# A change to a kernel

A Trainium2 kernel in raw Bass. Each change is traced through the code before it is run; then its result is given, and at the end why.

## The inputs

From the reference program:

~~~python
kernel_name = 'mk_prb_d1_jaxref_r8_7a434a'
_drawn_inputs = setup_inputs
def setup_inputs(seed: int=0):
    np.random.seed(seed)
    _w = jnp.asarray
    def _L0_attn_setup():
        import jax, jax.numpy as jnp
        import numpy as np
        B, N, D = (8, 128, 512)
        H = 8
        HEAD_DIM = D // H
        E = HEAD_DIM // H
        key = jax.random.key(seed)
        ks = jax.random.split(key, 7)
        s = 0.02
        return {'x': jax.random.normal(ks[0], (B, N, D), dtype=jnp.float32), 'Wqk_w': jax.random.normal(ks[1], (2 * HEAD_DIM, D), dtype=jnp.float32) * s, 'Wqk_b': jnp.zeros((2 * HEAD_DIM,), dtype=jnp.float32), 'Wv_w': jax.random.normal(ks[2], (HEAD_DIM, D), dtype=jnp.float32) * s, 'Wv_b': jnp.zeros((HEAD_DIM,), dtype=jnp.float32), 'Wo_w': jax.random.normal(ks[3], (D, HEAD_DIM), dtype=jnp.float32) * s, 'Wo_b': jnp.zeros((D,), dtype=jnp.float32)}
    _L0_attn_in = _L0_attn_setup()
    def _L0_ffn_setup():
        import jax, jax.numpy as jnp
        import numpy as np
        TOP_K = 2
        key = jax.random.key(seed)
        k0, k1, k2 = jax.random.split(key, 3)
        B, S, D, H, E = (4, 256, 512, 512, 8)
        sc = 1.0 / np.sqrt(D).astype(np.float32)
        x = jax.random.normal(k0, (B, S, D), dtype=jnp.float32)
        W_gate = jax.random.normal(k1, (D, E), dtype=jnp.float32) * sc
        b_gate = jnp.zeros((E,), dtype=jnp.float32)
        W_e = jax.random.normal(k2, (E, D, H), dtype=jnp.float32) * sc
        b_e = jnp.zeros((E, H), dtype=jnp.float32)
        return {'x': x, 'W_gate': W_gate, 'b_gate': b_gate, 'W_e': W_e, 'b_e': b_e}
    _L0_ffn_in = _L0_ffn_setup()
    _d = {'L0_attn_x': _L0_attn_in['x'], 'L0_attn_Wqk_w': _L0_attn_in['Wqk_w'], 'L0_attn_Wqk_b': _L0_attn_in['Wqk_b'], 'L0_attn_Wv_w': _L0_attn_in['Wv_w'], 'L0_attn_Wv_b': _L0_attn_in['Wv_b'], 'L0_attn_Wo_w': _L0_attn_in['Wo_w'], 'L0_attn_Wo_b': _L0_attn_in['Wo_b'], 'L0_ffn_W_gate': _L0_ffn_in['W_gate'], 'L0_ffn_b_gate': _L0_ffn_in['b_gate'], 'L0_ffn_W_e': _L0_ffn_in['W_e'], 'L0_ffn_b_e': _L0_ffn_in['b_e']}
    _x0 = _d['L0_attn_x']
    _d['L0_attn_x'] = jax.random.normal(jax.random.fold_in(jax.random.key(seed), 1), (4, 512, 512), dtype=_x0.dtype)
    del _x0
    return _d
def setup_inputs(seed=0):
    import zlib
    import numpy as np
    out = dict(_drawn_inputs(seed))
    spreads = {'L0_attn_Wqk_b': (0.0, 0.8),
     'L0_attn_Wv_b': (0.0, 0.8),
     'L0_attn_Wo_b': (0.0, 0.1),
     'L0_ffn_b_gate': (0.0, 0.1),
     'L0_ffn_b_e': (0.0, 0.1)}
    factors = {'L0_attn_Wqk_w': 8.0, 'L0_attn_Wv_w': 8.0, 'L0_attn_Wo_w': 8.0}
    for name, (base, spread) in spreads.items():
        noise = np.random.default_rng([zlib.crc32(name.encode()), seed]).standard_normal(out[name].shape)
        drawn = base * np.exp(spread * noise) if base else spread * noise
        out[name] = jnp.asarray(drawn.astype(out[name].dtype))
    for name, factor in factors.items():
        out[name] = (out[name] * factor).astype(out[name].dtype)
    return out
~~~

## The kernel

This version passes the check below. Parts that the changes do not touch are left out, as marked.

~~~python
from contextlib import ExitStack
import concourse.bass as bass
from concourse import mybir
F32 = mybir.dt.float32
F32R = mybir.dt.float32r
BF16 = mybir.dt.bfloat16
I32 = mybir.dt.int32
U32 = mybir.dt.uint32
ALU = mybir.AluOpType
ACT = mybir.ActivationFunctionType
AX = mybir.AxisListType
P = 128
B, N, D = 4, 512, 512
T = B * N
NT = T // P
KC = D // P
H, HE = 8, 8
HD = H * HE
G = 2
HG = H // G
NE, F = 8, 512
# ... lines 22 to 40 stand in the diff
    x_rows = x.rearrange("b n d -> (b n) d")
    out_rows = out.rearrange("b n d -> (b n) d")
    xn_dram = nc.dram_tensor("xn_rows", (T, D), F32).ap()
    y_dram = nc.dram_tensor("expert_rows", (NS * P, F), F32).ap()
    ctx = ExitStack()
    with ctx:
        def sb(name, shape, dt, where=ctx):
            return where.enter_context(nc.sbuf_tensor(name, shape, dt))
        def sem(name):
            return ctx.enter_context(nc.semaphore(name))
        ident = sb("ident", [P, P], F32)
        before = sb("before", [P, P], BF16)
        ones = sb("ones", [P, P], BF16)
        ramp_i = sb("ramp_i", [P, P], I32)
        ramp = sb("ramp", [P, P], F32)
        part_i = sb("part_i", [P, 1], I32)
        part = sb("part", [P, 1], F32)
        lower = sb("lower", [P, NE, NE], F32)
# ... lines 59 to 62 left out
        proj = sb("proj", [P, NT, PW], F32)
        slots_i = sb("slots_i", [P, 2, NT], I32)
        gather_i = sb("gather_i", [P, NS], I32)
# ... lines 66 to 72 left out
        row_max = sb("row_max", [P, 2, H, QT], F32)
        rows_era = ExitStack()
        row_in = sb("row_in", [P, RI, D], F32, rows_era)
        rows_era.close()
        rout = ExitStack()
        top_f = sb("top_f", [P, NT, 8], F32, rout)
        pick = sb("pick", [P, 2, NT, NE], F32, rout)
        mask = sb("mask", [P, NT + 1, NE], BF16, rout)
        place = sb("place", [P, NT + 1, NE], F32, rout)
        tiles_gt = sb("tiles_gt", [P, NE, NT], F32, rout)
        tri = sb("tri", [P, NE, NE], F32, rout)
        ecol = sb("ecol", [P, 4, NE], F32, rout)
        te_cmp = sb("te_cmp", [P, NS, NE], F32, rout)
        te_f = sb("te_f", [P, NS], F32, rout)
        slot_p = sb("slot_p", [P, 2, NT, NE], F32, rout)
# ... lines 88 to 104 stand in the diff
        wp_lo = sb("wp_lo", [P, KC, PW], F32R, sub)
        gate_w = sb("gate_w", [P, KC, NE], F32, sub)
        bias_p = sb("bias_p", [P, PW], F32, sub)
        sub.close()
        lay_0 = sb("lay_0", [P, QT, G * P], F32)
        k_t0 = sb("k_t0", [P, G, N], F32R)
        q_t0 = sb("q_t0", [P, G, N], F32R)
        era = ExitStack()
        bias_e = sb("bias_e", [P, NE, F], F32, era)
        w_split = sb("w_split", [P, NE, 2, KC, F], F32R, era)
        era.close()
        k_head1 = sb("k_head1", [P, H, N], F32R)
        k_head0 = sb("k_head0", [P, H, N], F32R)
        lay_1 = sb("lay_1", [P, QT, G * P], F32)
        lay_2 = sb("lay_2", [P, QT, G * P], F32)
        k_t1 = sb("k_t1", [P, G, N], F32R)
        q_t1 = sb("q_t1", [P, G, N], F32R)
        k_head2 = sb("k_head2", [P, H, N], F32R)
        lay_3 = sb("lay_3", [P, QT, G * P], F32)
        q_t2 = sb("q_t2", [P, G, N], F32R)
        v_ones = sb("v_ones", [P, NT, H, VC], F32)
# ... lines 126 to 133 left out
        lay = [lay_0, lay_1, lay_2, lay_3]
# ... lines 135 to 137 left out
        ps_s = ctx.enter_context(nc.psum_tensor("ps_s", [P, RS, 512], F32))
        ps_t = ctx.enter_context(nc.psum_tensor("ps_t", [P, 2, 512], F32))
        ps_o = ctx.enter_context(nc.psum_tensor("ps_o", [P, 512], F32))
        ps_m = ctx.enter_context(nc.psum_tensor("ps_m", [P, 2, 512], F32))
# ... lines 142 to 144 left out
        pool_step = sem("pool_step")
        dve_step = sem("dve_step")
# ... lines 147 to 166 left out
        hot_ready = sem("hot_ready")
        hot_used = sem("hot_used")
        tokens_found = sem("tokens_found")
        gather_ready = sem("gather_ready")
        rows_in = [sem(f"rows_in{s}") for s in range(RI)]
        rows_turned = sem("rows_turned")
        rows_hi = sem("rows_hi")
        rows_lo = sem("rows_lo")
        y_made = sem("y_made")
        y_biased = sem("y_biased")
# ... lines 177 to 185 stand in the diff
        scores_ready = sem("scores_ready")
        max_done = sem("max_done")
        max_laid = sem("max_laid")
        logits_ready = sem("logits_ready")
        exp_done = sem("exp_done")
# ... lines 191 to 193 left out
        acc_in = [sem(f"acc_in{i}") for i in range(NT)]
        ya_in = [sem(f"ya_in{i}") for i in range(NT)]
        yb_in = [sem(f"yb_in{i}") for i in range(NT)]
        y_relu = sem("y_relu")
        half_bias = sem("half_bias")
# ... lines 199 to 217 stand in the diff
        misc = list(FIRST)
        for n in range(NS):
            misc += tile_jobs(n)
        for b in range(B):
# ... lines 222 to 225 left out
        misc_no = {job: n for n, job in enumerate(misc)}
        def wait_kept(eng, job):
            m = misc_no[job]
            eng.wait_ge(misc_freed[m % 2], m // 2 + 1)
        def wait_filled(eng, job):
            eng.wait_ge(misc_filled, misc_no[job] + 1)
        def score_bank(n):
            if n < H * QT:
                return (ps_s[:, 2, :], ps_o[:])[n % 2]
            return ps_s[:, n % RS, :]
        def unit_scores(b, u):
# ... lines 237 to 242 stand in the diff
            def load_x(i):
                if i >= RI:
                    sp.wait_ge(xn_made, i - RI + 1)
                sp.dma_start(row_in[:, i % RI, :], x_rows[i * P:(i + 1) * P, :]).then_inc(x_in[i % RI], 16)
            load_x(0)
            load_x(1)
            sp.dma_start(row_mid[:, 0, :], wqk).then_inc(weights_in, 16)
            sp.dma_start(row_mid[0:HD, 1, :], wv).then_inc(weights_in, 16)
            wo_src = wo.rearrange("(c p) k -> p c k", p=P)
            wo_dst = row_mid[:, 2, :].rearrange("p (c k) -> p c k", c=KC)
            sp.dma_start(wo_dst[:, :, 0:HD], wo_src).then_inc(weights_in, 16)
            sp.dma_start(wo_dst[:, :, HD:2 * HD], wo_src).then_inc(weights_in, 16)
            sp.dma_start(gate_w[:], wg.rearrange("(c p) e -> p c e", p=P)).then_inc(weights_in, 16)
            def load_w(c):
                if c >= RW:
                    sp.wait_ge(w_lo_made, c - RW + 1)
                e, half = divmod(c, 2)
                src = we[e].rearrange("(c p) h -> p c h", p=P)[:, 2 * half:2 * half + 2, :]
                sp.dma_start(stage[:, c % RW, :, :], src).then_inc(w_in[c % RW], 16)
            for i in range(2, RI):
                load_x(i)
            def row(ap):
                return ap.rearrange("(a d) -> a d", a=1).to_broadcast([P, ap.shape[0]])
            sp.dma_start(bias_p[:, 0:2 * HD], row(bqk)).then_inc(biases_in, 16)
            sp.dma_start(bias_p[:, 2 * HD:3 * HD], row(bv)).then_inc(biases_in, 16)
            sp.dma_start(bias_p[:, 3 * HD:PW], row(bg)).then_inc(biases_in, 16)
            sp.dma_start(bias_o[:], row(bo)).then_inc(biases_in, 16)
            for c in range(RW):
                load_w(c)
            for i in range(NT):
                sp.wait_ge(xn_made, i + 1)
                sp.dma_start(xn_dram[i * P:(i + 1) * P, :], row_mid[:, i % 4, :]).then_inc(xn_out[i % 4], 16)
# ... lines 275 to 278 left out
            sp.wait_ge(projected, NT)
            sp.wait_ge(proj_kept, NT)
            sp.wait_ge(w_lo_made, 2 * NE)
            sp.wait_ge(w_hi_made, 2 * NE)
            sp.dma_start(bias_e[:], be.rearrange("(a e) h -> a e h", a=1).to_broadcast([P, NE, F])).then_inc(bias_e_in, 16)
# ... lines 284 to 290 stand in the diff
                    rows = slice(32 * j, 32 * j + 32)
                    sp.dma_start(k_head[b % 3][rows, g * HG + j, :].bitcast(F32), k_t[b % 2][rows, g, :].bitcast(F32)).then_inc(heads_in[b % 3][g], 16)
# ... lines 293 to 301 stand in the diff
                wait_kept(sp, ("out", i // QT, i % QT))
                sp.dma_start(out_rows[i * P:(i + 1) * P, :], res[:, i % 4, :]).then_inc(res_out[i % 4], 16)
            for g in range(G):
                load_heads(1, g)
            sp.wait_ge(y_made, NS)
            for i in range(QT):
                load_acc(i)
            for g in range(G):
                load_heads(2, g)
            for i in range(QT, NT):
                load_acc(i)
            for g in range(G):
                load_heads(3, g)
            for i in range(NT):
                store(i)
            for s in range(4):
                sp.wait_ge(res_out[s], 16 * NT // 4)
        @block.gpsimd
        def _(pool):
            steps = [0]
            def link(ins):
                steps[0] += 1
                ins.then_inc(pool_step, 1)
                pool.wait_ge(pool_step, steps[0])
            link(pool.memset(ident[:], 0.0))
            pool.affine_select(out=ident[:], in_=ident[:], compare_op=ALU.not_equal, fill=1.0, base=0,
                               pattern=[[-1, P]], channel_multiplier=1).then_inc(consts_ready, 1)
            pool.memset(eps_t[:], EPS).then_inc(consts_ready, 1)
            link(pool.memset(ones[:], 1.0))
            pool.affine_select(out=before[:], in_=ones[:], compare_op=ALU.is_gt, fill=0.0, base=0,
                               pattern=[[1, P]], channel_multiplier=-1).then_inc(consts_ready, 1)
            link(pool.iota(ramp_i[:], pattern=[[1, P]], base=0, channel_multiplier=0))
            pool.tensor_copy(ramp[:], ramp_i[:]).then_inc(consts_ready, 1)
            link(pool.iota(part_i[:], pattern=[[0, 1]], base=0, channel_multiplier=1))
            pool.tensor_copy(part[:], part_i[:]).then_inc(consts_ready, 1)
            link(pool.memset(lower[:], 1.0))
            pool.affine_select(out=lower[:], in_=lower[:], compare_op=ALU.is_gt, fill=0.0, base=0,
                               pattern=[[1, NE], [-1, NE]], channel_multiplier=0).then_inc(consts_ready, 1)
            for c in range(2 * NE):
                e, half = divmod(c, 2)
                pool.wait_ge(w_in[c % RW], 16 * (c // RW + 1))
                pool.wait_ge(w_hi_made, c + 1)
# ... lines 344 to 372 stand in the diff
            pool.wait_ge(gather_ready, 1)
            def gather(n):
                if n >= RI:
                    pool.wait_ge(rows_turned, n - RI + 1)
                pool.indirect_dma_start(row_in[:, n % RI, :], None, xn_dram,
                                        bass.IndirectOffsetOnAxis(ap=gather_i[:, n:n + 1], axis=0)).then_inc(rows_in[n % RI], 16)
# ... lines 379 to 381 left out
            pool.tensor_scalar(bias_o[:], bias_o[:], 0.5, None, ALU.mult).then_inc(half_bias, 1)
            pool.wait_ge(half_bias, 1)
            for n in range(NS):
                pool.wait_ge(y_relu, n + 1)
# ... lines 386 to 416 stand in the diff
                pool.wait_ge(before_it[i], 16)
                pool.indirect_dma_start(acc[:, i, :], None, y_dram,
                                        bass.IndirectOffsetOnAxis(ap=slots_i[:, r, i:i + 1], axis=0),
                                        compute_op=ALU.add).then_inc(landed[i], 16)
            for i in range(NT + 2):
                if i < NT:
# ... lines 423 to 428 stand in the diff
            def split_w(c):
                e, half = divmod(c, 2)
                act.wait_ge(w_in[c % RW], 16 * (c // RW + 1))
                act.activation(w_split[:, e, 0, 2 * half:2 * half + 2, :], stage[:, c % RW, :, :],
# ... lines 433 to 443 left out
            act.activation(wp_hi[:, :, 0:3 * HD], wp_ps, ACT.Copy).then_inc(weights_split, 1)
            act.wait_ge(weights_in, 80)
            act.activation(wp_hi[:, :, 3 * HD:PW], gate_w[:], ACT.Copy).then_inc(weights_split, 1)
            for i in range(NT):
# ... lines 448 to 451 left out
                if i == 1:
                    act.activation(wo_hi[:], ps_s[:, 2, :], ACT.Copy).then_inc(weights_split, 1)
# ... lines 454 to 464 left out
            def rows_high(n):
                act.wait_ge(rows_turned, n + 1)
                if n >= 2:
                    act.wait_ge(y_made, n - 1)
# ... lines 469 to 472 left out
            def keep(kind, b, g):
                m = misc_no[(kind, b, g)]
                act.wait_ge(misc_filled, m + 1)
                if kind == "k":
                    if b >= 2:
                        for part in range(G):
                            act.wait_ge(heads_in[(b - 2) % 3][part], 16 * HG * ((b - 2) // 3 + 1))
# ... lines 480 to 530 left out
        def _(dve):
            steps = [0]
            def link(ins):
                steps[0] += 1
                ins.then_inc(dve_step, 1)
                dve.wait_ge(dve_step, steps[0])
            dve.memset(ps_o[:], 0.0).then_inc(dve_step, 1)
            steps[0] += 1
            def moments(g):
                for i in (2 * g, 2 * g + 1):
                    dve.wait_ge(x_in[i % RI], 16 * (i // RI + 1))
                    dve.bn_stats(stats[:, g % 2, i % 2, :], row_in[:, i % RI, :]).then_inc(dve_step, 1)
                    steps[0] += 1
                for i in (2 * g, 2 * g + 1):
                    dve.wait_ge(dve_step, steps[0] - 1 + i % 2 if i % 2 else steps[0] - 1)
                    dve.bn_aggr(mv[:, i, :], stats[:, g % 2, i % 2, :]).then_inc(dve_step, 1)
                    steps[0] += 1
                dve.wait_ge(dve_step, steps[0])
                ts = slice(2 * g, 2 * g + 2)
                dve.tensor_scalar(small[:, 0, ts], mv[:, ts, 1], EPS, None, ALU.add).then_inc(var_ready, 1)
            def scales(g):
                ts = slice(2 * g, 2 * g + 2)
# ... lines 553 to 560 left out
                dve.scalar_tensor_tensor(out=small[:, 6, ts], in0=mv[:, ts, 0], scalar=-1.0,
                                         in1=small[:, 5, ts], op0=ALU.mult, op1=ALU.mult).then_inc(norm_ready, 1)
            def low(i):
# ... lines 564 to 566 left out
                dve.tensor_tensor(t_lo[:, i % 2, :], ps_t[:, i % 2, :], t_hi[:, i % 2, :].bitcast(F32),
                                  ALU.subtract).then_inc(lo_made, 1)
            def keep_proj(i):
# ... lines 570 to 572 left out
                dve.tensor_tensor(proj[:, i, :], ps_s[:, i % 2, 0:PW], bias_p[:], ALU.add).then_inc(proj_kept, 1)
            def top(i):
# ... lines 575 to 577 left out
                dve.max_index(top_i[:, i, :], top_v[:, i, :], logits).then_inc(dve_step, 1)
# ... lines 579 to 584 left out
            dve.tensor_tensor(wp_lo[:, :, 0:3 * HD], wp_ps, wp_hi[:, :, 0:3 * HD].bitcast(F32), ALU.subtract).then_inc(weights_split, 1)
            dve.tensor_tensor(wp_lo[:, :, 3 * HD:PW], gate_w[:], wp_hi[:, :, 3 * HD:PW].bitcast(F32),
                              ALU.subtract).then_inc(weights_split, 1)
            for i in range(NT):
# ... lines 589 to 591 left out
                if i == 1:
                    dve.wait_ge(weights_split, 5)
                    dve.tensor_tensor(wo_lo[:], ps_s[:, 2, :], wo_hi[:].bitcast(F32), ALU.subtract).then_inc(weights_split, 1)
# ... lines 595 to 602 left out
            dve.wait_ge(dve_step, steps[0])
            link(dve.tensor_copy(top_f[:], top_i[:]))
            dve.wait_ge(consts_ready, 6)
            ramp8 = ramp[:, 0:NE].unsqueeze(1).to_broadcast([P, NT, NE])
            for r in range(2):
                ins = dve.tensor_tensor(pick[:, r], ramp8, top_f[:, :, r:r + 1].to_broadcast([P, NT, NE]), ALU.is_equal)
                ins.then_inc(dve_step, 1)
                steps[0] += 1
# ... lines 611 to 658 stand in the diff
                                  ALU.subtract).then_inc(rows_lo, 1)
            dve.wait_ge(experts_known, 1)
            dve.wait_ge(bias_e_in, 16)
            def maximum(b, h, i):
                n = QT * (H * b + h) + i
                dve.wait_ge(scores_ready, n + 1)
                if b >= 2 and h == 0 and i == 0:
                    dve.wait_ge(max_laid, 2 * (b - 1))
                dve.tensor_reduce(row_max[:, b % 2, h, i:i + 1], score_bank(n), AX.X, ALU.max).then_inc(max_done, 1)
            def lay_max(b, g):
                dve.wait_ge(max_done, QT * (H * b + HG * (g + 1)))
                dve.wait_ge(q_laid, QT * (b + 1))
                mx = row_max[:, b % 2, HG * g:HG * (g + 1), :].rearrange("p h i -> p i h")
                heads = lay[Q_LAY[b]][:].rearrange("p i (h c) -> p i h c", c=32)[:, :, HG * g:HG * (g + 1), :]
                link(dve.tensor_scalar(heads[:, :, :, 0].bitcast(F32R), mx, -1.0, None, ALU.mult))
                dve.scalar_tensor_tensor(out=heads[:, :, :, 1], in0=mx, scalar=-1.0, in1=heads[:, :, :, 0],
                                         op0=ALU.mult, op1=ALU.subtract).then_inc(max_laid, 1)
            for n in range(NS + 1):
                if n < NS:
                    rows_low(n)
                if n >= 1:
                    e = dve.value_load(expert_i[0:1, n - 1:n], min_val=0, max_val=NE - 1)
                    dve.wait_ge(y_made, n)
                    if n > 4:
                        dve.wait_ge(y_out[(n - 1) % 4], 16 * ((n - 1) // 4))
                    dve.tensor_tensor(row_mid[:, (n - 1) % 4, :], ps_s[:, (n - 1) % 2, :], bias_e[:, bass.ds(e, 1), :].rearrange("p a h -> p (a h)"),
                                      ALU.add).then_inc(y_biased, 1)
                    if 0 <= n - ZERO_AT < 4:
                        hs = slice(2 * (n - ZERO_AT), 2 * (n - ZERO_AT) + 2)
                        dve.memset(k_head0[:, hs, :].bitcast(F32), 0.0).then_inc(heads_zero[0], 1)
                    for s in tile_scores(n - 1):
# ... lines 690 to 697 stand in the diff
                sums = ps_m[:, m % 2, :].rearrange("p (i j c) -> p i j c", j=HG, c=32)
                if b >= 1 and g == 0:
                    wait_filled(dve, ("turn", b - 1, 0))
                link(dve.reciprocal(o_inv[:], sums[:, :, :, HE]))
                cs = slice(g * HG * HE, (g + 1) * HG * HE)
                exact = o_exact[:, :, cs].rearrange("p i (j e) -> p i j e", e=HE)
                for i in range(QT - 1):
                    dve.tensor_tensor(exact[:, i], sums[:, i, :, 0:HE], o_inv[:, i, :].unsqueeze(2).to_broadcast([P, HG, HE]), ALU.mult).then_inc(dve_step, 1)
                    steps[0] += 1
                i = QT - 1
                dve.tensor_tensor(exact[:, i], sums[:, i, :, 0:HE], o_inv[:, i, :].unsqueeze(2).to_broadcast([P, HG, HE]), ALU.mult).then_inc(misc_freed[m % 2], 1)
                dve.wait_ge(dve_step, steps[0])
                dve.wait_ge(misc_freed[m % 2], m // 2 + 1)
                link(dve.tensor_copy(o_tok[:, :, cs].bitcast(F32R), o_exact[:, :, cs]))
                dve.tensor_tensor(o_tok[:, :, HD + g * HG * HE:HD + (g + 1) * HG * HE], o_exact[:, :, cs],
                                  o_tok[:, :, cs], ALU.subtract).then_inc(o_laid, 1)
            def result(b, i):
# ... lines 715 to 720 left out
                dve.tensor_tensor(res[:, n % 4, :], ps_m[:, m % 2, :], acc[:, n, :], ALU.add).then_inc(misc_freed[m % 2], 1)
            def serve(jobs):
                for kind, b, g in jobs:
                    if kind == "o":
# ... lines 725 to 731 stand in the diff
                    head = unit_scores(b, u)
                    for half, jobs in enumerate((mid, end)):
                        if head:
                            maximum(head[0], head[1], 2 * half)
                            maximum(head[0], head[1], 2 * half + 1)
                        serve(jobs)
                    if head and head[1] % HG == HG - 1:
                        lay_max(head[0], head[1] // HG)
            serve(LAST)
        @block.tensor
        def _(pe):
            pe.wait_ge(consts_ready, 1)
            pe.wait_ge(weights_in, 80)
            for c in range(KC):
                pe.transpose(ps_m[:, c // 2, (c % 2) * 256:(c % 2) * 256 + P], row_mid[:, 0, c * P:(c + 1) * P], ident[:])
                mm = pe.transpose(ps_m[:, c // 2, (c % 2) * 256 + P:(c % 2) * 256 + P + HD], row_mid[0:HD, 1, c * P:(c + 1) * P],
                                  ident[0:HD, 0:HD])
            mm.then_inc(weights_turned, 1)
            for c in range(KC):
                mm = pe.transpose(ps_s[:, 2, c * P:(c + 1) * P], row_mid[:, 2, c * P:(c + 1) * P], ident[:])
            mm.then_inc(weights_turned, 1)
            def turn(i):
# ... lines 754 to 756 left out
                for c in range(KC):
                    mm = pe.transpose(ps_t[:, i % 2, c * P:(c + 1) * P], row_mid[:, i % 4, c * P:(c + 1) * P], ident[:])
                mm.then_inc(turned, 1)
            def project(i):
# ... lines 761 to 767 left out
                for c in range(KC):
                    ks = slice(c * P, (c + 1) * P)
                    for a, w in ((t_hi, wp_hi), (t_hi, wp_lo), (t_lo, wp_hi)):
                        mm = pe.matmul(ps_s[:, i % 2, 0:PW], a[:, i % 2, ks], w[:, c, :], start=(n == 0), stop=(n == 3 * KC - 1))
                        n += 1
                mm.then_inc(projected, 1)
            for i in range(NT):
                turn(i)
# ... lines 776 to 778 left out
            def fill(kind, b, g):
                m = misc_no[(kind, b, g)]
                if m >= 2:
                    pe.wait_ge(misc_freed[m % 2], m // 2)
                bank = ps_m[:, m % 2, :]
                if kind in ("k", "q", "max"):
                    if kind == "k":
                        pe.wait_ge(k_laid, QT * (b + 1))
                    elif kind == "q":
                        pe.wait_ge(q_laid, QT * (b + 1))
                    else:
                        pe.wait_ge(max_laid, 2 * b + g + 1)
                    src = lay[(K_LAY if kind == "k" else Q_LAY)[b]]
                    for i in range(QT):
                        mm = pe.transpose(bank[:, i * P:(i + 1) * P], src[:, i, g * P:(g + 1) * P], ident[:])
                elif kind == "o":
                    pe.wait_ge(o_kept, 2 * b + g + 1)
                    for i in range(QT):
                        mm = pe.transpose(bank[:, i * P:(i + 1) * P], o_sum[:, g, i * P:(i + 1) * P], ident[:])
                elif kind == "turn":
                    pe.wait_ge(o_laid, 2 * b + 2)
                    for i in range(QT):
                        mm = pe.transpose(bank[:, i * P:(i + 1) * P], o_tok[:, i, :], ident[:])
                else:
                    wait_kept(pe, ("turn", b, 0))
                    ts = slice(g * P, (g + 1) * P)
                    pe.matmul(bank, o_t[:, ts], wo_hi[:], start=True, stop=False)
                    mm = pe.matmul(bank, o_t[:, ts], wo_lo[:], start=False, stop=True)
                mm.then_inc(misc_filled, 1)
            def scores(b, h, i):
                n = QT * (H * b + h) + i
# ... lines 810 to 812 left out
                if H * QT <= n < H * QT + RS:
                    pe.wait_ge(max_done, H * QT)
                elif n >= RS:
                    pe.wait_ge(max_done, n + 1 - (RS if n >= H * QT else 2))
# ... lines 817 to 829 left out
            def values(b, u):
# ... lines 831 to 833 left out
                pe.wait_ge(v_laid, b + 2)
                if n == 0:
                    pe.wait_ge(max_done, H * QT)
                if kt == 0 and n > 0:
                    pe.wait_ge(o_kept, 2 * b + g)
                for j in range(HG):
                    mm = pe.matmul(ps_o[32 * j:32 * j + VC, :], v_ones[:, QT * b + kt, g * HG + j, :], probs[:, n % 2, j, :],
                                   start=(kt == 0), stop=(kt == QT - 1))
                mm.then_inc(pv_done, 1)
            pe.wait_ge(mask_ready, 2)
            counts = ps_s[:, 0, 0:(NT + 1) * NE].rearrange("p (i e) -> p i e", e=NE)
            pe.matmul(counts[:, :, :], before[:], mask[:, :, :], start=True, stop=False)
            for i in range(NT):
                later = NT - i
# ... lines 848 to 864 stand in the diff
                    pe.wait_ge(rows_lo, n - 1)
                for c in range(KC):
                    mm = pe.transpose(ps_t[:, n % 2, c * P:(c + 1) * P], row_in[:, n % RI, c * P:(c + 1) * P], ident[:])
                mm.then_inc(rows_turned, 1)
            pe.wait_ge(experts_known, 1)
            pe.wait_ge(w_hi_made, 2 * NE)
            pe.wait_ge(w_lo_made, 2 * NE)
            turn_rows(0)
            for n in range(NS):
                e = pe.value_load(expert_i[0:1, n:n + 1], min_val=0, max_val=NE - 1)
                if n + 1 < NS:
# ... lines 876 to 881 left out
                for c in range(KC):
                    ks = slice(c * P, (c + 1) * P)
                    for a, w in ((t_hi, 0), (t_hi, 1), (t_lo, 0)):
                        rhs = w_split[:, bass.ds(e, 1), w, c, :].rearrange("p a h -> p (a h)")
                        mm = pe.matmul(ps_s[:, n % 2, :], a[:, n % 2, ks], rhs, start=(k == 0), stop=(k == 3 * KC - 1))
                        k += 1
                mm.then_inc(y_made, 1)
# ... lines 889 to 892 left out
            pe.wait_ge(y_biased, NS)
            pe.wait_ge(rows_lo, NS)
# ... lines 895 to 932 left out
~~~

## The check

Each version is built for the chip and then run in the instruction-level simulator with its race detector on. The run must end, and the outputs must be finite and agree with the reference within bounds. A version can fail by a data race, a semaphore race, a deadlock, NaN or inf, wrong values, a read of memory that it has not written, or a refusal by the build. The simulator fills memory that was never written with NaN and refuses most reads of bytes that still belong to an earlier tile.

## Change 1, to the kernel above

~~~diff
--- before.py
+++ after.py
@@ -22,19 +22,21 @@
 PW = 3 * HD + NE
 QT = N // P
 NS = (2 * T + NE * (P - 1)) // P
+NSE = NS + NS % 2
 NC = 2 * NT
 EPS = 1e-5
 VC = HE + 1
 RI = 6
 RW = 5
 RS = 3
-K_LAY, Q_LAY = (0, 2, 0, 0), (0, 1, 2, 3)
+K_LAY, Q_LAY = (0, 2, 3, 0), (0, 1, 2, 3)
 FREE_0, FREE_1 = NT, 2 * NT
 ZERO_AT = FREE_0 + 1
-COPY_AT = ZERO_AT + 3
-SCORES_AT = COPY_AT + 1
+COPY_AT = ZERO_AT, ZERO_AT + 2
+SCORES_AT = ZERO_AT + 4
 MAX_AT = SCORES_AT + HG * QT // 2 + 1
-K_AT, Q_AT = FREE_1 + 2, FREE_1 + 4
+LAY_AT = FREE_1 + 1
+K_AT, Q_AT = LAY_AT + QT - 1, LAY_AT + QT
 assert SCORES_AT + H * QT // 2 <= NS and Q_AT < NS - 1
 LAG = 2
 def attention_and_experts(nc, x, wqk, bqk, wv, bv, wo, bo, wg, bg, we, be, out):
@@ -88,17 +90,16 @@
         slot_f = sb("slot_f", [P, 2, NT], F32, rout)
         slot_r = sb("slot_r", [P, 2, 2, NT], I32, rout)
         slot_q = sb("slot_q", [P, 2, NC], F32, rout)
-        hot_tile = sb("hot_tile", [P, NC, NS], BF16, rout)
-        tok_f = sb("tok_f", [P, 2, NS], F32, rout)
+        token_f = sb("token_f", [P, NT], F32, rout)
         rout.close()
         sb("row_in_place", [P, RI, D], F32)
         turned_era = ExitStack()
         t_hi = sb("t_hi", [P, 2, D], F32R, turned_era)
         t_lo = sb("t_lo", [P, 2, D], F32R, turned_era)
         turned_era.close()
-        hot_row = sb("hot_row", [P, 2, 4, P], BF16)
-        hot_val = sb("hot_val", [P, NC, 2, NS], BF16)
-        sb("hot_gap", [P, 4 * D - NC * NS - 4 * P], F32)
+        hot_row = sb("hot_row", [P, 3, 4, P], F32R)
+        hot_val = sb("hot_val", [P, 3, 4, NSE], F32R)
+        sb("hot_gap", [P, 4 * D - 12 * P - 12 * NSE], F32)
         sub = ExitStack()
         stage = sb("stage", [P, RW, 2, F], F32, sub)
         wp_hi = sb("wp_hi", [P, KC, PW], F32R, sub)
@@ -177,9 +178,11 @@
         y_done = sem("y_done")
         y_out = [sem(f"y_out{s}") for s in range(4)]
         heads_zero = [sem(f"heads_zero{s}") for s in range(3)]
+        pair_zero = sem("pair_zero")
         k_laid = sem("k_laid")
         q_laid = sem("q_laid")
         v_laid = sem("v_laid")
+        lay_zero = sem("lay_zero")
         misc_filled = sem("misc_filled")
         misc_freed = [sem("misc_freed0"), sem("misc_freed1")]
         heads_in = [[sem(f"heads_in{s}_{g}") for g in range(G)] for s in range(3)]
@@ -199,19 +202,18 @@
         exp_table = sem("exp_table")
         res_out = [sem(f"res_out{s}") for s in range(4)]
         def misc_plan(b, u):
-            plan = {0: ([], [("k", b + 2, 0)]),
-                    1: ([("o", b - 1, 1)], [("k", b + 2, 1)]),
-                    2: ([("q", b + 2, 0)], [("max", b, 1)] if b >= 1 else []),
-                    3: ([("turn", b - 1, 0)], [("q", b + 2, 1)]),
+            plan = {0: ([], []),
+                    1: ([("o", b - 1, 1)], [("max", 0, 1)] if b == 0 else []),
+                    2: ([("k", b + 2, 0)], [("max", b, 1)] if b >= 1 else []),
+                    3: ([("turn", b - 1, 0)], [("k", b + 2, 1)]),
                     4: ([("out", b - 1, 0)], [("out", b - 1, 1)]),
                     5: ([("o", b, 0)], [("out", b - 1, 2)]),
                     6: ([("out", b - 1, 3)], [("max", b + 1, 0)]),
-                    7: ([], [])}[u]
+                    7: ([("q", b + 2, 0)], [("q", b + 2, 1)])}[u]
             return [[j for j in half if 0 <= j[1] < B] for half in plan]
         FIRST = [("k", 0, 0), ("k", 0, 1), ("q", 0, 0), ("q", 0, 1)]
         def tile_jobs(n):
-            return {MAX_AT: [("max", 0, 0)], K_AT: [("k", 1, 0), ("k", 1, 1)], Q_AT: [("q", 1, 0), ("q", 1, 1)],
-                    NS - 1: [("max", 0, 1)]}.get(n, [])
+            return {MAX_AT: [("max", 0, 0)], K_AT: [("k", 1, 0), ("k", 1, 1)], Q_AT: [("q", 1, 0), ("q", 1, 1)]}.get(n, [])
         def tile_scores(n):
             return range(2 * (n - SCORES_AT), 2 * (n - SCORES_AT) + 2) if 0 <= n - SCORES_AT < H * QT // 2 else ()
         LAST = [("o", B - 1, 1), ("turn", B - 1, 0)] + [("out", B - 1, i) for i in range(QT)]
@@ -237,6 +239,20 @@
             n = 2 * HG * b + u - LAG
             return divmod(n + H, H) if 0 <= n < H * (B - 1) else None
         wp_ps = ps_m[:].rearrange("p a (c n) -> p (a c) n", c=2)[:, :, 0:3 * HD]
+        def lay_out(eng, step, steps, b, which, tiles=range(QT)):
+            s, first, hi_at, lo_at, laid = ((0, 0.0, (2, 10), 18, q_laid) if which == "q" else
+                                            (1, 1.0, (2, 18), 10, k_laid))
+            exact = proj[:, QT * b:QT * (b + 1), 0:2 * HD].rearrange("p i (h e s) -> p i h e s", e=HE, s=2)[:, :, :, :, s]
+            heads = lay[(Q_LAY if which == "q" else K_LAY)[b]][:].rearrange("p i (h c) -> p i h c", c=32)
+            for i in tiles:
+                for at in hi_at:
+                    eng.tensor_copy(heads[:, i, :, at:at + HE].bitcast(F32R), exact[:, i]).then_inc(step, 1)
+                eng.memset(heads[:, i, :, 0:2], first).then_inc(step, 1)
+                steps[0] += 3
+            eng.wait_ge(step, steps[0])
+            for i in tiles:
+                eng.tensor_tensor(heads[:, i, :, lo_at:lo_at + HE], exact[:, i], heads[:, i, :, hi_at[0]:hi_at[0] + HE],
+                                  ALU.subtract).then_inc(laid, 1)
         block = ctx.enter_context(nc.Block())
         @block.sync
         def _(sp):
@@ -284,7 +300,9 @@
             def load_heads(b, g):
                 wait_kept(sp, ("k", b, g))
                 if b < 3:
-                    sp.wait_ge(heads_zero[b], G if b else 4)
+                    sp.wait_ge(heads_zero[b], 2 * (g + 1) - (b == 1))
+                    if b == 1:
+                        sp.wait_ge(pair_zero, 1)
                 else:
                     sp.wait_ge(logits_ready, (b - 2) * 2 * HG * HG)
                 for j in range(HG):
@@ -293,9 +311,8 @@
             for n in range(NS):
                 sp.wait_ge(y_done, n + 1)
                 sp.dma_start(y_dram[n * P:(n + 1) * P, :], row_mid[:, n % 4, :]).then_inc(y_out[n % 4], 16)
-                if n == COPY_AT:
-                    for g in range(G):
-                        load_heads(0, g)
+                if n in COPY_AT:
+                    load_heads(0, COPY_AT.index(n))
             def load_acc(i):
                 sp.dma_start(acc[:, i, :], x_rows[i * P:(i + 1) * P, :]).then_inc(acc_in[i], 16)
             def store(i):
@@ -344,29 +361,15 @@
                 cs = slice(2 * half, 2 * half + 2)
                 pool.tensor_tensor(w_split[:, e, 1, cs, :], stage[:, c % RW, :, :], w_split[:, e, 0, cs, :].bitcast(F32),
                                    ALU.subtract).then_inc(w_lo_made, 1)
-            def lay_out(b, which):
-                s, first, hi_at, lo_at, laid = ((0, 0.0, (2, 10), 18, q_laid) if which == "q" else
-                                                (1, 1.0, (2, 18), 10, k_laid))
-                exact = proj[:, QT * b:QT * (b + 1), 0:2 * HD].rearrange("p i (h e s) -> p i h e s", e=HE, s=2)[:, :, :, :, s]
-                heads = lay[(Q_LAY if which == "q" else K_LAY)[b]][:].rearrange("p i (h c) -> p i h c", c=32)
-                pool.memset(heads[:, :, :, 0:2], first).then_inc(pool_step, 1)
-                for i in range(QT):
-                    for at in hi_at:
-                        pool.tensor_copy(heads[:, i, :, at:at + HE].bitcast(F32R), exact[:, i]).then_inc(pool_step, 1)
-                steps[0] += 1 + 2 * QT
-                pool.wait_ge(pool_step, steps[0])
-                for i in range(QT):
-                    pool.tensor_tensor(heads[:, i, :, lo_at:lo_at + HE], exact[:, i], heads[:, i, :, hi_at[0]:hi_at[0] + HE],
-                                       ALU.subtract).then_inc(laid, 1)
             pool.wait_ge(w_hi_made, 2 * NE)
             pool.wait_ge(w_lo_made, 2 * NE)
             pool.wait_ge(projected, NT)
             pool.wait_ge(proj_kept, NT)
             link(pool.memset(lay_0[:], 0.0))
-            lay_out(0, "k")
+            lay_out(pool, pool_step, steps, 0, "k")
             for g in range(G):
                 wait_filled(pool, ("k", 0, g))
-            lay_out(0, "q")
+            lay_out(pool, pool_step, steps, 0, "q")
             for s in range(4):
                 pool.wait_ge(xn_out[s], 16 * NT // 4)
             pool.wait_ge(xn_made, NT)
@@ -386,31 +389,19 @@
                 pool.tensor_tensor(row_mid[:, n % 4, :], row_mid[:, n % 4, :], bias_o[:], ALU.add).then_inc(y_done, 1)
                 if n + RI < NS:
                     gather(n + RI)
+                if n == FREE_1 - 1:
+                    pool.wait_ge(y_made, FREE_1)
+                    pool.memset(lay_2[:], 0.0).then_inc(lay_zero, 1)
                 if n == FREE_1:
-                    pool.wait_ge(y_made, FREE_1)
-                    link(pool.memset(lay_2[:], 0.0))
-                    lay_out(1, "k")
-                if n == FREE_1 + 1:
-                    link(pool.memset(lay_1[:], 0.0))
-                    lay_out(1, "q")
+                    pool.memset(lay_1[:], 0.0).then_inc(lay_zero, 1)
             pool.wait_ge(y_made, NS)
             pool.wait_ge(y_biased, NS)
-            pool.memset(k_head1[:, HG:H, :].bitcast(F32), 0.0).then_inc(heads_zero[1], 1)
-            pool.memset(v_ones[:, :, :, HE:VC], float(HD) ** 0.5).then_inc(v_laid, 1)
-            for b in range(B):
-                ts = slice(QT * b, QT * (b + 1))
-                pool.tensor_copy(v_ones[:, ts, :, 0:HE],
-                                 proj[:, ts, 2 * HD:3 * HD].rearrange("p i (h e) -> p i h e", e=HE)).then_inc(v_laid, 1)
+            for hs in (slice(2, 4), slice(4, 6), slice(6, 8)):
+                pool.memset(k_head1[:, hs, :].bitcast(F32), 0.0).then_inc(heads_zero[1], 1)
+            for h in range(0, H, 2):
+                pool.memset(k_head2[:, h:h + 2, :].bitcast(F32), 0.0).then_inc(heads_zero[2], 1)
             wait_filled(pool, ("max", 0, 1))
-            lay_out(2, "k")
-            wait_filled(pool, ("k", 1, 1))
-            lay_out(2, "q")
-            for g in range(G):
-                pool.memset(k_head2[:, g * HG:(g + 1) * HG, :].bitcast(F32), 0.0).then_inc(heads_zero[2], 1)
-            link(pool.memset(lay_3[:], 0.0))
-            lay_out(3, "q")
-            wait_filled(pool, ("k", 2, 1))
-            lay_out(3, "k")
+            lay_out(pool, pool_step, steps, 3, "k")
             for s in range(4):
                 pool.wait_ge(y_out[s], 16 * ((NS - s + 3) // 4))
             def add_rows(i, r, before_it, landed):
@@ -423,6 +414,9 @@
                     add_rows(i, 0, acc_in, ya_in)
                 if i >= 2:
                     add_rows(i - 2, 1, ya_in, yb_in)
+                if i == NT // 2:
+                    wait_filled(pool, ("k", 2, 1))
+                    lay_out(pool, pool_step, steps, 3, "q")
         @block.scalar
         def _(act):
             act.wait_ge(consts_ready, 2)
@@ -611,48 +605,43 @@
             dve.memset(mask[:, NT, :], 0.0).then_inc(mask_ready, 1)
             dve.wait_ge(dve_step, steps[0])
             dve.tensor_tensor(mask[:, 0:NT, :], pick[:, 0], pick[:, 1], ALU.add).then_inc(mask_ready, 1)
+            link(dve.tensor_scalar(token_f[:], ramp[:, 0:NT], float(P), None, ALU.mult))
+            link(dve.tensor_scalar(token_f[:], token_f[:], part[:, 0:1], None, ALU.add))
             dve.wait_ge(counted, 1)
             ps_c = ps_s[:, 0, 0:(NT + 1) * NE].rearrange("p (i e) -> p i e", e=NE)
-            link(dve.tensor_copy(place[:], ps_c))
             thresholds = ramp[:, 0:NT].unsqueeze(1).to_broadcast([P, NE, NT])
-            counts = ecol[:, 0, :]
-            link(dve.tensor_scalar(counts, place[:, NT, :], 1.0 / P, None, ALU.mult))
-            link(dve.tensor_tensor(tiles_gt[:], counts.unsqueeze(2).to_broadcast([P, NE, NT]), thresholds, ALU.is_gt))
+            link(dve.scalar_tensor_tensor(out=tiles_gt[:], in0=ps_c[:, NT, :].unsqueeze(2).to_broadcast([P, NE, NT]), scalar=1.0 / P,
+                                          in1=thresholds, op0=ALU.mult, op1=ALU.is_gt))
             link(dve.tensor_reduce(ecol[:, 1, :], tiles_gt[:], AX.X, ALU.add))
             link(dve.tensor_tensor(tri[:], lower[:], ecol[:, 1:2, :].to_broadcast([P, NE, NE]), ALU.mult))
             link(dve.tensor_reduce(ecol[:, 2, :], tri[:], AX.X, ALU.add))
-            link(dve.tensor_tensor(ecol[:, 3, :], ecol[:, 1, :], ecol[:, 2, :], ALU.add))
             link(dve.tensor_scalar(ecol[:, 0, :], ecol[:, 2, :], float(P), None, ALU.mult))
-            link(dve.tensor_tensor(place[:, 0:NT, :], place[:, 0:NT, :], ecol[:, 0:1, :].to_broadcast([P, NT, NE]), ALU.add))
+            link(dve.tensor_tensor(place[:, 0:NT, :], ps_c[:, 0:NT, :], ecol[:, 0:1, :].to_broadcast([P, NT, NE]), ALU.add))
             for r in range(2):
-                link(dve.tensor_tensor(slot_p[:, r], place[:, 0:NT, :], pick[:, r], ALU.mult))
+                dve.tensor_tensor(slot_p[:, r], place[:, 0:NT, :], pick[:, r], ALU.mult).then_inc(dve_step, 1)
+            steps[0] += 2
+            dve.wait_ge(dve_step, steps[0])
             link(dve.tensor_reduce(slot_f[:], slot_p[:], AX.X, ALU.add))
             link(dve.tensor_copy(slots_i[:], slot_f[:]))
-            link(dve.tensor_scalar(slot_r[:, 0], slots_i[:], P - 1, None, ALU.bitwise_and))
-            link(dve.tensor_scalar(slot_r[:, 1], slots_i[:], P.bit_length() - 1, None, ALU.arith_shift_right))
+            dve.tensor_scalar(slot_r[:, 0], slots_i[:], P - 1, None, ALU.bitwise_and).then_inc(dve_step, 1)
+            dve.tensor_scalar(slot_r[:, 1], slots_i[:], P.bit_length() - 1, None, ALU.arith_shift_right).then_inc(dve_step, 1)
+            steps[0] += 2
+            dve.wait_ge(dve_step, steps[0])
             link(dve.tensor_copy(slot_q[:], slot_r[:].rearrange("p a r i -> p a (r i)")))
-            ramp_s = ramp[:, 0:NS].unsqueeze(1).to_broadcast([P, NC, NS])
-            link(dve.tensor_tensor(hot_tile[:], ramp_s, slot_q[:, 1, :].unsqueeze(2).to_broadcast([P, NC, NS]), ALU.is_equal))
-            for r in range(2):
-                tile_no = ramp[:, 0:NT].unsqueeze(2).to_broadcast([P, NT, NS])
-                cs = slice(r * NT, (r + 1) * NT)
-                dve.tensor_tensor(hot_val[:, cs, 0, :], hot_tile[:, cs, :], tile_no, ALU.mult).then_inc(hot_ready, 1)
-            dve.tensor_scalar(hot_val[:, :, 1, :], hot_tile[:], part[:, 0:1], None, ALU.mult).then_inc(hot_ready, 1)
-            for c in range(NC // 4):
-                if c >= 2:
-                    dve.wait_ge(hot_used, c - 1)
-                ramp_r = ramp[:].unsqueeze(1).to_broadcast([P, 4, P])
-                slot_row = slot_q[:, 0, 4 * c:4 * c + 4].unsqueeze(2).to_broadcast([P, 4, P])
-                dve.tensor_tensor(hot_row[:, c % 2], ramp_r, slot_row, ALU.is_equal).then_inc(hot_ready, 1)
+            for c in range(NC):
+                if c % 4 == 0 and c >= 12:
+                    dve.wait_ge(hot_used, c // 4 - 2)
+                at = (c // 4) % 3, c % 4
+                dve.tensor_scalar(hot_row[:, at[0], at[1], :], ramp[:], slot_q[:, 0, c:c + 1], None, ALU.is_equal).then_inc(hot_ready, 1)
+                dve.tensor_scalar(hot_val[:, at[0], at[1], :], ramp[:, 0:NSE], slot_q[:, 1, c:c + 1], token_f[:, c % NT:c % NT + 1],
+                                  ALU.is_equal, ALU.mult).then_inc(hot_ready, 1)
+            link(dve.tensor_tensor(ecol[:, 3, :], ecol[:, 1, :], ecol[:, 2, :], ALU.add))
             link(dve.tensor_tensor(te_cmp[:], ecol[:, 3:4, :].to_broadcast([P, NS, NE]),
                                    ramp[:, 0:NS].unsqueeze(2).to_broadcast([P, NS, NE]), ALU.is_le))
             link(dve.tensor_reduce(te_f[:], te_cmp[:], AX.X, ALU.add))
             dve.tensor_scalar(expert_i[:], te_f[:], float(NE - 1), None, ALU.min).then_inc(experts_known, 1)
             dve.wait_ge(tokens_found, 1)
-            found = ps_s[:, 1, 0:2 * NS].rearrange("p (a n) -> p a n", a=2)
-            link(dve.tensor_copy(tok_f[:], found))
-            dve.scalar_tensor_tensor(out=gather_i[:], in0=tok_f[:, 0, :], scalar=float(P), in1=tok_f[:, 1, :],
-                                     op0=ALU.mult, op1=ALU.add).then_inc(gather_ready, 1)
+            dve.tensor_copy(gather_i[:], ps_s[:, 1, 0:NS]).then_inc(gather_ready, 1)
             def rows_low(n):
                 dve.wait_ge(rows_hi, n + 1)
                 dve.tensor_tensor(t_lo[:, n % 2, :], ps_t[:, n % 2, :], t_hi[:, n % 2, :].bitcast(F32),
@@ -690,8 +679,22 @@
                         maximum(0, s // QT, s % QT)
                     if n == MAX_AT:
                         lay_max(0, 0)
+                    if 0 <= n - LAY_AT < QT:
+                        dve.wait_ge(lay_zero, 2)
+                        for which in ("k", "q"):
+                            lay_out(dve, dve_step, steps, 1, which, (n - LAY_AT,))
             dve.wait_ge(y_biased, NS)
-            dve.memset(k_head1[:, 0:HG, :].bitcast(F32), 0.0).then_inc(heads_zero[1], 1)
+            dve.memset(k_head1[:, 0:2, :].bitcast(F32), 0.0).then_inc(pair_zero, 1)
+            lay_max(0, 1)
+            dve.memset(v_ones[:, :, :, HE:VC], float(HD) ** 0.5).then_inc(v_laid, 1)
+            for b in range(B):
+                ts = slice(QT * b, QT * (b + 1))
+                dve.tensor_copy(v_ones[:, ts, :, 0:HE],
+                                proj[:, ts, 2 * HD:3 * HD].rearrange("p i (h e) -> p i h e", e=HE)).then_inc(v_laid, 1)
+            link(dve.memset(lay_3[:], 0.0))
+            lay_out(dve, dve_step, steps, 2, "k")
+            wait_filled(dve, ("k", 1, 1))
+            lay_out(dve, dve_step, steps, 2, "q")
             def lay_o(b, g):
                 m = misc_no[("o", b, g)]
                 dve.wait_ge(misc_filled, m + 1)
@@ -725,7 +728,6 @@
                         lay_o(b, g)
                     elif kind == "out":
                         result(b, g)
-            lay_max(0, 1)
             for b in range(B):
                 for u in range(2 * HG):
                     mid, end = misc_plan(b, u)
@@ -848,17 +850,18 @@
                 mm = pe.matmul(counts[:, i + 1:NT + 1, :], ones[:], mask[:, i:i + 1, :].to_broadcast([P, later, NE]),
                                start=False, stop=(i == NT - 1))
             mm.then_inc(counted, 1)
-            for job in FIRST:
+            for job in FIRST[:2]:
                 fill(*job)
-            pe.wait_ge(hot_ready, 3)
             for c in range(NC):
                 if c % 4 == 0:
-                    pe.wait_ge(hot_ready, 4 + c // 4)
-                mm = pe.matmul(ps_s[:, 1, 0:2 * NS], hot_row[:, (c // 4) % 2, c % 4, :], hot_val[:, c].rearrange("p a n -> p (a n)"),
-                               start=(c == 0), stop=(c == NC - 1))
+                    pe.wait_ge(hot_ready, 2 * (c + 4))
+                at = (c // 4) % 3, c % 4
+                mm = pe.matmul(ps_s[:, 1, 0:NSE], hot_row[:, at[0], at[1], :], hot_val[:, at[0], at[1], :], start=(c == 0), stop=(c == NC - 1))
                 if c % 4 == 3 and c < NC - 1:
                     mm.then_inc(hot_used, 1)
             mm.then_inc(tokens_found, 1)
+            for job in FIRST[2:]:
+                fill(*job)
             def turn_rows(n):
                 pe.wait_ge(rows_in[n % RI], 16 * (n // RI + 1))
                 if n >= 2:
~~~

### Trace

1. Inventory, in diff order.
   - Constants: `NSE`, `K_LAY` (0,2,3,0), `COPY_AT` now a pair, `SCORES_AT`, `LAY_AT`, `K_AT`, `Q_AT`.
   - Memory: `hot_tile` and `tok_f` go, `token_f` comes; `hot_row` and `hot_val` become F32R, three groups deep.
   - Semaphores: `pair_zero`, `lay_zero`.
   - `misc_plan` and `tile_jobs` reordered; ("max", 0, 1) moves to b=0, u=1.
   - `lay_out` is shared and per tile. SP: new `heads_zero` counts, split `load_heads(0, g)`.
   - Pool keeps the layouts of batch 0 and batch 3. DVE takes batches 1 and 2, `v_ones`, `lay_3` zeroing and part of `k_head1`.
   - DVE routing is rewritten around `ps_c`, `hot_ready`, `hot_used` and `gather_i`.
   - PE: `FIRST` is split around the index matmuls.

2. Constants. NT=16, NC=32, NS=5112//128=39, NSE=40. ZERO_AT=17, COPY_AT=(17,19), SCORES_AT=21, MAX_AT=30, LAY_AT=33, K_AT=36, Q_AT=37. The assert needs 37<=39 and 37<38, so it holds.

3. Hot region bytes. `hot_row` 3·4·128·4=6144, `hot_val` 3·4·40·4=1920, gap 4·(2048−1536−480)=128: 8192. The old sum is 2048+4992+1152=8192, which is also the size of `t_hi` plus `t_lo`, whose place it takes. Can `t_hi` be rewritten while index matmuls read? `rows_high(0)` waits for `rows_turned`, which PE signals after the last index matmul in its own order. Matmuls complete in program order, so this closes.

4. Ring of hot groups. Each c adds 2 to `hot_ready`; PE waits for `2 * (c + 4)`: 8 at c=0, 32 at c=12, 64 at c=28, of 64 in all. `hot_used` receives 7 increments; DVE waits for 1 at c=12 and 5 at c=28. Group 3 rewrites buffer 0 only after group 0 is used. No cycle and no early overwrite.

5. Index values. Column c has token `128*(c % 16) + p`, at most 2047, needing 11 significant bits. `token_f` is written with two links before use, and `part` is covered by `consts_ready` 6. The one-hot matmul gives one token per filled slot and 0 for empty ones. The kernel's own hi/lo split shows that F32R rounds; its exact width is in no printed line, but 11 bits is modest. The output is 40 columns, in bank 1 of `ps_s`, and `gather_i` is copied from 39 of them after `tokens_found`.

6. Direct reads of `ps_c`. Does PE overwrite bank 0 first? Its next write there is tile 0, behind `experts_known`, which DVE raises later than both reads. Each instruction has one PSUM tensor input, within the VectorE rule.

7. Heads zeroing. Batch 0: SP waits for 2 at n=17 and 4 at n=19; DVE raises these at n=17..20. DVE at n=20 needs `y_out[3] >= 64`, the store of tile 15, already issued. Batch 1: counts 1 and 3 from Pool plus `pair_zero`, covering heads 0:2, 2:4, then 4:8. Batch 2: 2 and 4 of four ordered Pool memsets. These hold.

8. Batch 1 layouts. Pool zeros `lay_2` at n=31 after `y_made` 32, and `lay_1` at n=32. DVE at n=33 waits for `lay_zero` 2; Pool's step 32 needs tile 32 biased, done earlier in the same DVE iteration. DVE lays tiles 0..3 at n=33..36; PE's K_AT fill needs `k_laid` 8, reached at n=36 without needing a later matmul. Per tile, `steps` grows by 3 for two copies and one memset, which matches.

9. Who raises `k_laid` afterwards? In the new code both engines do:
   - DVE, after `y_biased` NS: `lay_max(0, 1)`, the `v_ones` work, `link(dve.memset(lay_3[:], 0.0))`, then `lay_out(dve, ..., 2, "k")`: 4 increments, 8 to 12.
   - Pool: `wait_filled(pool, ("max", 0, 1))`, then `lay_out(pool, ..., 3, "k")`: 4 increments on the same semaphore.
   The reader is PE: fill ("k", 2, 0) waits `k_laid >= QT * (b + 1)` = 12, then transposes `lay_3`.

10. Is Pool's batch 3 held behind DVE's batch 2? Job ("max", 0, 1) waits on PE for `max_laid >= 2`, raised by `lay_max(0, 1)`, which DVE runs before laying batch 2. Its bank needs `misc_freed`: the order is FIRST 0..3, max 4, k 5 and 6, q 7 and 8, max 9. Job 9 needs bank 1 freed by job 7, a q job, again earlier than batch 2's layout. So `misc_filled` can reach 10 while DVE is still on `v_ones` or zeroing `lay_3`.

11. Could other waits close it? `values` at b=0 waits `v_laid` 2, met before DVE starts the `lay_3` memset. The `max_done` wait for n=35 (33) would follow DVE's layout, but it belongs to u=2, after job 9 in u=1; Pool needs only job 9. Whatever PE waits for later cannot delay Pool's increments, and no printed PE wait at job 9 names DVE's batch 2 work. The PE loop body is left out; the plan fixes the order of the jobs.

12. Consequence in numbers. `k_laid` stands at 8. Pool may add 4 for `lay_0` while DVE has added 0 for `lay_3`; 12 is met. PE can then transpose `lay_3` during its memset or its copies. The four needed increments and the four foreign ones are unordered, so the wait can be met by different ones. Formerly Pool alone laid 2 and then 3, which kept the count meaningful.

13. Same question for `q_laid`. Pool lays batch 3 q after `wait_filled(("k", 2, 1))`, job 11, in the end half of u=3. By then, if PE issues the u=2 scores first, n=35 needs `max_done` 33, raised by a DVE `maximum` behind the batch 2 q layout on a FIFO engine. That one appears ordered; the loop body is not printed.

14. `lay_0` for batch 3 k: its last reader is job 9, which Pool waits for. `lay_3` for batch 3 q: its last k reader is job 11, also waited for. Both storage reuses close.

15. Weighing. Routing, memory and zeroing hold. The fault lies in the shared count `k_laid`: two engines raise it with no order between them before PE's wait for 12. The read of `lay_3` unordered with DVE's writes is its consequence, possible only in some schedules, while the ambiguous wait exists in every one. The forecast is that the race detector will report a semaphore race on `k_laid`.

Verdict before the run: it fails with a semaphore race (chance of passing: 6 in 100).

### Result

The version failed with a semaphore race.

~~~text
SemaphoreRace: Pool (I-705) increments semaphore 161:k_laid from 12 to 13 and is not ordered after PE (I-6992)'s wait for it >= 12, which can be met by DVE (I-2979) (incremented it to 9), DVE (I-2980) (incremented it to 10), DVE (I-2981) (incremented it to 11), DVE (I-2982) (incremented it to 12) and also by DVE (I-2979) (incremented it to 9), DVE (I-2980) (incremented it to 10), DVE (I-2981) (incremented it to 11) and this update: on hardware the wait may pass after either.
~~~

## Trying a fix

Step 9 names both writers of `k_laid`, and step 12 the count 12. DVE's `lay_out(..., 2, "k")` gives 9 to 12, while Pool's batch 3 layout gives 13. A repair must order Pool behind DVE's increments. Step 13 rests `q_laid` on an unprinted order, so it gets the same guard.

~~~diff
--- before.py
+++ after.py
@@ -402,4 +402,5 @@
                 pool.memset(k_head2[:, h:h + 2, :].bitcast(F32), 0.0).then_inc(heads_zero[2], 1)
             wait_filled(pool, ("max", 0, 1))
+            pool.wait_ge(k_laid, 3 * QT)
             lay_out(pool, pool_step, steps, 3, "k")
             for s in range(4):
@@ -417,4 +418,5 @@
                 if i == NT // 2:
                     wait_filled(pool, ("k", 2, 1))
+                    pool.wait_ge(q_laid, 3 * QT)
                     lay_out(pool, pool_step, steps, 3, "q")
         @block.scalar
~~~

Pool can add to either count only after DVE's batch 2 increments brought it to 12, so PE's wait for 12 counts only those. No cycle appears: DVE's batch 2 layouts wait on PE's ("k", 1, 1) fill and earlier work, never on a later Pool step, and totals stay 16. The remaining risk is a second race in the reordered jobs or in left-out lines, which the first stop may have hidden. Chance of passing: 83 in 100.

The patched version passed the check.

The pass confirms that the two waits together close the reported race; the patched version was not run on a chip, and the `q_laid` wait was not tested alone. This cures the fault but gives up any overlap of Pool's batch 3 layouts with DVE's batch 2 layouts of the same kind. "A repair must order Pool behind DVE's increments" is too strong: order after PE's wait would also do. "Pool can add to either count only after" holds for batch 3 alone, as `lay_out(pool, pool_step, steps, 0, "k")` adds four earlier. "Counts only those" is loose in the same way: PE's wait for 12 on `k_laid` also counts those four and DVE's four of batch 1.

## Why change 1 failed

An increment that a wait for at least a count did not count is safe if it is ordered after the wait, or after the increments that the wait counted. The message shows the rule. Before the change, Pool laid both batches in its own order, with `wait_filled(pool, ("k", 2, 1))` before `lay_out(3, "k")`. The printed lines allow harm on a chip as well: PE could transpose `lay_3` before DVE finished it. That holds unless the PE loop body, which is left out, puts the `max_done` wait for 33 before job ("k", 2, 0) (not run).

The trace in hindsight. The forecast was right. Steps 9 and 10 decided it, and both hold. The message shows the mix as three increments from DVE and one from Pool. Step 12's mix of four from Pool and none from DVE is possible by the printed lines but was not seen in the run. Steps 11 and 13 place the `max_done` 33 wait by the PE loop body, which is left out. Step 13's finding that `q_laid` is ordered stays open: the message names only `k_laid`, and the patched version guards both.

To carry over. When work that raises one counting semaphore is divided between engines, check for each threshold that the later producer's increments stay ordered after the wait or after all the increments meant for it, and look for a moved wait, such as `wait_filled(pool, ("k", 2, 1))`, that used to give that order.
